# A change to a kernel

A Trainium2 kernel in raw Bass. Each change is traced through the code before it is run; then its result is given, and at the end why.

## The inputs

The reference program's inputs, by name, type and shape:

~~~text
x: float32 [1250, 512]
src: int32 [20000]
dst: int32 [20000]
edge_weight: float32 [20000]
node_vec1: float32 [1250, 1]
L0_gnn_W: float32 [512, 512]
L1_gnn_f_w1: float32 [64, 16]
L1_gnn_f_b1: float32 [16]
L1_gnn_f_w2: float32 [16, 16]
L1_gnn_f_b2: float32 [16]
L1_gnn_s1_w: float32 [4, 16, 512]
L1_gnn_s1_b: float32 [4, 512]
L1_gnn_b1_w: float32 [4, 16, 512]
L1_gnn_b1_b: float32 [4, 512]
L1_gnn_wq: float32 [4, 512, 512]
L1_gnn_bq: float32 [4, 512]
L1_gnn_wk: float32 [4, 512, 512]
L1_gnn_bk: float32 [4, 512]
L1_gnn_wv: float32 [4, 512, 512]
L1_gnn_bv: float32 [4, 512]
L1_gnn_wo: float32 [4, 512, 512]
L1_gnn_bo: float32 [4, 512]
L1_gnn_s2_w: float32 [4, 16, 512]
L1_gnn_s2_b: float32 [4, 512]
L1_gnn_b2_w: float32 [4, 16, 512]
L1_gnn_b2_b: float32 [4, 512]
L1_gnn_m_w1: float32 [4, 512, 512]
L1_gnn_m_b1: float32 [4, 512]
L1_gnn_m_w2: float32 [4, 512, 512]
L1_gnn_m_b2: float32 [4, 512]
L2_gnn_eps: float32 [1]
L2_gnn_W1: float32 [512, 512]
L2_gnn_b1: float32 [512]
L2_gnn_gamma1: float32 [512]
L2_gnn_beta1: float32 [512]
L2_gnn_W2: float32 [512, 512]
L2_gnn_b2: float32 [512]
L2_gnn_gamma2: float32 [512]
L2_gnn_beta2: float32 [512]
L3_gnn_Ws: float32 [8, 512, 64]
L3_gnn_Wb: float32 [8, 64]
L3_gnn_a_w: float32 [8, 128]
L3_gnn_a_b: float32 [8]
~~~

## The kernel

This version passes the check below. Parts that the changes do not touch are left out, as marked.

~~~python
from contextlib import ExitStack
import numpy as np
import concourse.bass as bass
from concourse import mybir
ALU = mybir.AluOpType
ACT = mybir.ActivationFunctionType
AX = mybir.AxisListType
F32 = mybir.dt.float32
F32R = mybir.dt.float32r
BF16 = mybir.dt.bfloat16
F16 = mybir.dt.float16
I32 = mybir.dt.int32
NODES, DIM, EDGES = 1250, 512, 20000
TILE = 125
TILES = NODES // TILE
ETILES = EDGES // TILE
SETS = 5
BAND = 32
BANDS = -(-NODES // BAND)
WIDE = BANDS * BAND
SPAN = 4
# ... lines 22 to 24 left out
CUTS = [(0, 512), (512, 1024), (1024, NODES)]
# ... lines 26 to 29 left out
HEADS3, HDIM3 = 8, 64
# ... lines 31 to 40 left out
def edge_layer(nc, fx, psum, src, dst, weight, count_rows, x, log_rows, w0, noise, f_w1, f_b1, f_w2, f_b2, bq, bk, b1):
    with ExitStack() as ctx:
        def sem(name):
            return ctx.enter_context(nc.semaphore(name))
# ... lines 45 to 48 left out
        cols = place("edge_columns", [128, 3, ETILES], F32)
# ... lines 50 to 121 left out
        stat_own = sem("stats_step")
# ... lines 123 to 125 left out
        def region(b):
            return psum[0:TILE, (b % 2) * 3 * BANK:(b % 2) * 3 * BANK + TILES * SPAN * BAND]
# ... lines 128 to 146 left out
        def _(sp):
# ... lines 148 to 154 left out
            sp.dma_start(fx.nodes[0:TILE], x.rearrange("(t p) d -> p t d", p=TILE)).then_inc(x_loaded, 16)
# ... lines 156 to 193 left out
        def _(dve):
# ... lines 195 to 220 left out
            for a in range(3):
                step(v.tensor_copy(cols[0:TILE, a, :], psum[0:TILE, a * BANK:a * BANK + ETILES]))
            w, r = cols[0:TILE, 2, :], rest[0:TILE]
# ... lines 224 to 257 left out
            def weights_of(b):
                dve.wait_ge(band_copied, b + 1)
                view = region(b).rearrange("p (j k d) -> p j k d", k=SPAN, d=BAND)[:, :, 1:SPAN, :]
                v.tensor_reduce(weight_src[0:TILE, :, b * BAND:(b + 1) * BAND], view.rearrange("p j k d -> p j d k"),
# ... lines 262 to 288 left out
            def condition_low(k):
                (a, z), rows = CUTS[k], slice(64, 96)
# ... lines 291 to 301 left out
            for b in range(BANDS):
                end, skew = load(dve, 1, b), load(dve, 2, b)
                with dve.Fori(begin, end) as n:
# ... lines 305 to 308 left out
                    for k in range(SETS):
                        dve.wait_ge(oh_free, n * SETS + (k + 1))
                        if k == 0:
                            v.tensor_tensor(plain, ids[0:TILE, b * BAND:(b + 1) * BAND].unsqueeze(1).broadcast_to([TILE, SETS, BAND]),
                                            cols[0:TILE, 1, bass.ds(t, SETS)].unsqueeze(2).broadcast_to([TILE, SETS, BAND]),
                                            ALU.is_equal).then_inc(band_half, 1)
                        v.tensor_scalar(onehot[0:TILE, k, :], ids[0:TILE, 0:NODES], cols[0:TILE, 0, bass.ds(t + k, 1)], None,
# ... lines 316 to 330 left out
                begin = end
# ... lines 332 to 334 left out
            for i in range(TILES + 1):
                if i < TILES:
                    here = fx.nodes[0:TILE, i, :]
# ... lines 338 to 342 left out
                    norm_stats(dve, fx, i % 2, here, stat_own, i + 1, var_ready)
                if i >= 1:
                    here = fx.nodes[0:TILE, i - 1, :]
# ... lines 346 to 348 left out
        def _(pe):
# ... lines 350 to 371 left out
            def product(b, n):
                at = n % 2
                for q in range(SETS):
                    pe.wait_ge(oh_ready, n * (SETS + 1) + (2 + q))
                    for k in range(TILES):
                        mm = pe.matmul(region(b)[:, k * 128:(k + 1) * 128], onehot[0:TILE, q, k * TILE:(k + 1) * TILE],
# ... lines 378 to 388 left out
            def inner_piece(k):
                a, z = CUTS[k]
# ... lines 391 to 393 left out
            def condition_piece(k):
                a, z = CUTS[k]
# ... lines 396 to 398 left out
            def edge_sum(q, c):
# ... lines 400 to 403 left out
                for k in range(TILES):
                    mm = pe.matmul(SUM_BANK[:, c * 128:c * 128 + n], fx.nodes[0:TILE, k, c * 128:(c + 1) * 128],
# ... lines 406 to 429 left out
            for b in range(BANDS):
                end = load(pe, 1, b)
# ... lines 432 to 435 left out
                with pe.Fori(begin, end) as n:
# ... lines 437 to 442 left out
                begin = end
# ... lines 444 to 453 left out
        def _(act):
            act.wait_ge(consts, 3)
            for k in range(SETS):
                nc.scalar.activation(kept[0:1, 0, k:k + 1], ones[0:1, 0:1], ACT.Copy).then_inc(oh_free, 1)
            act.wait_ge(ready, 1)
            def copy_unit(q, u):
# ... lines 460 to 463 left out
                nc.scalar.activation(kept[:, q % 2, 4 * u * TILE:4 * u * TILE + n], TURN_BANK[:, 0:n], ACT.Copy).then_inc(unturn, 1)
            def copy_sums(q):
                n = width(q)
                act.wait_ge(sums, CHUNKS * (q + 1))
                for c in range(CHUNKS):
                    nc.scalar.activation(sum_t[c][:, q * 128:q * 128 + n], SUM_BANK[:, c * 128:c * 128 + n], ACT.Copy).then_inc(sums_ready, 1)
# ... lines 470 to 475 left out
            def after_band(b):
# ... lines 477 to 481 left out
                if b in INNER_AT:
                    k = INNER_AT[b]
                    a, z = CUTS[k]
                    act.wait_ge(inner_prod, k + 1)
                    nc.scalar.activation(inner[:, a:z], TURN_BANK[0:COND, 0:z - a], ACT.Silu, bias=fb1[:, :]).then_inc(inner_ready, 1)
                if b in COND_AT:
                    k = COND_AT[b]
                    a, z = CUTS[k]
# ... lines 490 to 495 left out
            for b in range(BANDS):
                end = load(act, 1, b)
                act.wait_ge(oh_free, SETS * end + SETS)
                view = region(b).rearrange("p (j k d) -> p j k d", k=SPAN, d=BAND)
                nc.scalar.activation(count_src[0:TILE, :, b * BAND:(b + 1) * BAND], view[:, :, 0, :], ACT.Copy).then_inc(band_copied, 1)
# ... lines 501 to 519 left out
LAST_AT = WORK_AT + TILES * DIM * 4 + 640
# ... lines 521 to 525 left out
class LastWeights:
    def __init__(self, nc):
        place = packer(nc, WORK_AT + TILES * DIM * 4)
        self.bias_a = place("score_bias_row", [128, HEADS3], F32)
# ... lines 530 to 537 left out
class Fixed:
    def __init__(self, nc):
# ... lines 540 to 555 left out
        self.nodes = packer(nc, WORK_AT)("nodes", [128, TILES, DIM], F32)
        self.count_src = packer(nc, LOGS_AT)("counts", [128, TILES, WIDE], F32)
        self.count_dst = packer(nc, LOGS_AT)("counts_by_target", [128, TILES, WIDE], F32)
        self.before = packer(nc, HEADW_AT)("layer_input", [128, TILES, DIM], F32)
# ... lines 560 to 568 left out
def norm_stats(dve, fx, at, rows, own, own_value, var_ready):
    dve.bn_stats(fx.stats[0:TILE, at, :], rows).then_inc(own, 1)
# ... lines 571 to 580 left out
def three(pe, out, left, right, first, last):
    (lh, ll), (rh, rl) = left, right
    pe.matmul(out, lh, rh, start=first, stop=False, skip_group_check=True)
    pe.matmul(out, lh, rl, start=False, stop=False, skip_group_check=True)
    return pe.matmul(out, ll, rh, start=False, stop=last, skip_group_check=True)
def second_layer(nc, fx, psum, spill, count_rows, next_eps, wq, wk, wv, wo, m1, m2, bv, bo, b2, s1, sb1, t1, tb1, s2, sb2, t2, tb2):
    with ExitStack() as ctx:
        def sem(name):
            return ctx.enter_context(nc.semaphore(name))
# ... lines 590 to 594 left out
        for q, at in (("a", SLOT_A_AT), ("b", SLOT_B_AT)):
# ... lines 596 to 600 left out
            other_first.append([place(f"other_first_keys_{q}_{p}", [128, CUTS[0][1]], F32R) for p in ("high", "low")])
            place = packer(nc, at)
            queries.append([place(f"queries_{q}_{p}", [128, NODES], F32R) for p in ("high", "low")])
            keys.append([[place(f"keys_{q}_{k}_{p}", [128, z - a], F32R) for p in ("high", "low")] for k, (a, z) in enumerate(CUTS)])
# ... lines 605 to 616 left out
        other_last = [place(f"other_last_keys_{p}", [128, NODES - CUTS[2][0]], F32R) for p in ("high", "low")]
# ... lines 618 to 624 left out
        def sem(name):
            return ctx.enter_context(nc.semaphore("L1_" + name))
# ... lines 627 to 657 left out
        peaked = sem("peaked")
# ... lines 659 to 688 left out
        STEPS, LAG, DRAIN = TILES * HEADS1, 3, 2
# ... lines 690 to 694 left out
        def bank(n):
            return psum[:, n * BANK:(n + 1) * BANK]
# ... lines 697 to 702 left out
        def cols(t):
            return slice(t * TILE, (t + 1) * TILE)
# ... lines 705 to 712 left out
        def kept_rows(t):
            return early[0:TILE, t, :] if t < EARLY else fx.nodes[0:TILE, t, :]
# ... lines 715 to 726 left out
        def projected(b, h, c, part):
            w, cut = projection_of(h, c)
            return queries[scored_slot(b)][part][:, CUTS[cut][0]:CUTS[cut][1]] if w == 0 else keys_of(b, h, cut)[part][:, :]
# ... lines 730 to 737 left out
        def row_scores(dve, scores, i, T, scale):
# ... lines 739 to 742 left out
            dve.tensor_scalar(p[:, 1:2], p[:, 0:1], MASKED * 1e-5, -1.0, ALU.max, ALU.mult).then_inc(peaked, 1)
# ... lines 744 to 751 left out
        def _(sp):
# ... lines 753 to 778 left out
            def block_inputs(b):
# ... lines 780 to 789 left out
                for t0, t1_ in SPILLS:
                    sp.wait_ge(x_done, 10 * b + t1_)
                    for a, z in ROW_PARTS:
                        sp.dma_start(spill[b].rearrange("(t p) d -> p t d", p=TILE)[a:z, t0:t1_], fx.nodes[a:z, t0:t1_]).then_inc(x_spilled, 16)
# ... lines 794 to 797 left out
            for b in range(LAYERS1):
# ... lines 799 to 830 left out
                for k, t in enumerate(range(EARLY, TILES, 2)):
                    for a, z in ROW_PARTS:
                        sp.dma_start(fx.nodes[a:z, t:t + 2], kept[a:z, t:t + 2]).then_inc(x_back[k], 16)
# ... lines 834 to 849 left out
            first = spill[0].rearrange("(t p) d -> p t d", p=TILE)
            for k, (t0, t1_) in enumerate(SPILLS):
                for a, z in ROW_PARTS:
                    sp.dma_start(fx.before[a:z, t0:t1_], first[a:z, t0:t1_]).then_inc(x_back[k], 16)
# ... lines 854 to 857 left out
        def _(pool):
# ... lines 859 to 882 left out
            def between(bp):
                b = bp
                if b >= 0:
                    first, second = slot_weights[scored_slot(b)], slot_weights[attended_slot(b)]
# ... lines 887 to 894 left out
                    def with_second_bias(t):
# ... lines 896 to 898 left out
                        nc.gpsimd.tensor_tensor(fx.nodes[0:TILE, t, :], fx.nodes[0:TILE, t, :], slot_row[scored_slot(b)][0:TILE, :],
# ... lines 900 to 902 left out
                    for i in range(2):
                        split(b, 16 + i, first[0][:, i, :], first[1][:, i, :])
                    for t in range(EARLY, 6):
                        with_output_bias(t)
                    for i in range(2, 4):
                        split(b, 16 + i, first[0][:, i, :], first[1][:, i, :])
# ... lines 909 to 967 left out
        def _(pe):
            def modulation(b, ph, t):
# ... lines 970 to 973 left out
                for k in range(2):
                    mm = pe.matmul(bank(k)[0:TILE], fx.cond[:, cols(t)], sw[:, k, :], start=True, stop=True)
# ... lines 976 to 987 left out
            def rows_product(t, out, weights, split=None, attended=None):
                for c in range(CHUNKS):
# ... lines 990 to 993 left out
                    mm = three(pe, out[0:TILE], [p[:, c, cols(t)] for p in pair_y], [p[:, c, :] for p in weights],
# ... lines 995 to 1010 left out
            def output_rows(b, t):
                if t == 0:
                    pe.wait_ge(scored, 40 * b + 39)
                elif t == 4:
                    pe.wait_ge(o_done, 40 * b + 40)
                elif t >= 3:
# ... lines 1017 to 1024 left out
            def value_rows(b, t):
# ... lines 1026 to 1028 left out
                elif b > 0:
                    pe.wait_ge(h_rows, 20 * b)
                rows_product(t, bank(4 + t % 2), slot_weights[attended_slot(b)], 24 * b + 2 if t == 0 else None).then_inc(v_prod, 1)
            def project(b, h, c):
                w, cut = projection_of(h, c)
                a, z = CUTS[cut]
# ... lines 1035 to 1070 left out
            for b in range(LAYERS1):
                between(b - 1)
                def scores(h, i):
# ... lines 1074 to 1077 left out
                    elif i >= 2:
# ... lines 1079 to 1081 left out
                    for cut, (a, z) in enumerate(CUTS):
                        at = BANK * score_bank(h, i)
                        mm = three(pe, psum[0:TILE, at + a:at + z], [p[:, cols(i)] for p in queries[scored_slot(b)]],
                                   [p[:, :] for p in keys_of(b, h, cut)], True, True)
                    mm.then_inc(qk_done, 1)
                def weighted(h, i):
# ... lines 1088 to 1093 left out
                    elif T >= 1:
# ... lines 1095 to 1101 left out
                for h in range(HEADS1):
                    for i in range(TILES):
# ... lines 1104 to 1106 left out
                        if i >= LAG:
                            weighted(h, i - LAG)
                        elif h > 0:
                            weighted(h - 1, i - LAG + TILES)
                weighted(HEADS1 - 1, TILES - 3)
                pe.wait_ge(scored, 40 * b + 40)
                between_step(b, 0)
                weighted(HEADS1 - 1, TILES - 2)
                between_step(b, 1)
                weighted(HEADS1 - 1, TILES - 1)
            between(LAYERS1 - 1)
        @block.scalar
        def _(act):
            def turned_high(b, ph, t):
                act.wait_ge(y_turned, 20 * b + 10 * ph + t + 1)
                nc.scalar.activation(y_h[:, :, cols(t)], bank(4 * (t % 2) + 2)[:, 0:4 * TILE].rearrange("p (c n) -> p c n", c=4),
                                     ACT.Copy).then_inc(y_high, 1)
# ... lines 1124 to 1126 left out
            def condition_high(b):
# ... lines 1128 to 1131 left out
                nc.scalar.activation(sw[64:96], raw[:, :, :], ACT.Copy).then_inc(cond_own, 1)
                nc.scalar.activation(sw[0:32], raw[:, :, :], ACT.Copy).then_inc(cond_own, 1)
            def projected_high(b, h, c):
                w, cut = projection_of(h, c)
                wait_apart(act, fx, proj_prod, 24 * b + 6 * h + c + 1)
                nc.scalar.activation(projected(b, h, c, 0), bank(projection_bank(h, c))[:, 0:CUTS[cut][1] - CUTS[cut][0]], ACT.Identity,
                                     bias=fx.qkb[:, w, HEADS1 * b + h:HEADS1 * b + h + 1]).then_inc(proj_high, 1)
            def hidden_rows(b, k):
# ... lines 1140 to 1146 left out
                if half == 1:
                    act.wait_ge(h_rows, 20 * b + 4 * n + 4)
                    nc.scalar.activation(y_h[:, :, 250 * n:250 * n + 250], hidden[:, n % 2], ACT.Copy).then_inc(h_high, 1)
            def between_step(bp, s):
# ... lines 1151 to 1160 left out
                if b < LAYERS1:
# ... lines 1162 to 1164 left out
                    if 0 <= t < TILES:
# ... lines 1166 to 1168 left out
                        nc.scalar.activation(v_h[0:TILE, t, :], vf[0:TILE, t % 2, :], ACT.Copy).then_inc(v_high, 1)
                    t = s - AFTER - 4
                    if 0 <= t < TILES:
# ... lines 1172 to 1174 left out
                        nc.scalar.activation(vf[0:TILE, t % 2, :], bank(4 + t % 2)[0:TILE], ACT.Copy).then_inc(v_copied, 1)
# ... lines 1176 to 1182 left out
            for b in range(LAYERS1):
# ... lines 1184 to 1186 left out
                def attended_high(c):
                    act.wait_ge(proj_prod, 24 * b + 24)
                    act.wait_ge(o_done, 40 * b + 10 * c + 10)
                    nc.scalar.activation(y_h[:, c, :], attended[attended_slot(b)][:, c, :], ACT.Copy).then_inc(att_high, 1)
                def exponentials(h, i):
                    T = 40 * b + 10 * h + i
                    act.wait_ge(peaked, T + 1)
# ... lines 1194 to 1196 left out
                def high_part(h, i):
# ... lines 1198 to 1201 left out
                    nc.scalar.activation(parts[0:TILE, T % 2, 0:TILES, 0:TILE], by_tile(prob[0:TILE, T % 2, :]), ACT.Copy,
                                         scale=fx.mass[0:TILE, i, 2:3]).then_inc(part_high, 1)
                def attend(h, i):
                    T = 40 * b + 10 * h + i
                    act.wait_ge(pv_done, T + 1)
                    if h < HEADS1 - 1:
                        nc.scalar.activation(attended[attended_slot(b)][:, h, cols(i)], bank(weighted_bank(h, i))[:, 0:TILE], ACT.Copy).then_inc(o_done, 1)
                    else:
                        nc.scalar.activation(y_h[:, h, cols(i)], bank(weighted_bank(h, i))[:, 0:TILE], ACT.Copy).then_inc(att_high, 1)
                act.wait_ge(parts_clear, b + 2)
                for h in range(HEADS1):
                    more = h < HEADS1 - 1
                    for i in range(TILES):
                        if i >= 1:
                            high_part(h, i - 1)
                        elif h > 0:
# ... lines 1218 to 1225 left out
                        elif h > 0:
# ... lines 1227 to 1236 left out
        def _(dve):
            def stats(b, ph, t):
                L = 20 * b + 10 * ph + t
                norm_stats(dve, fx, t % 2, fx.nodes[0:TILE, t, :], stats_own, L + 1, var_ready)
# ... lines 1241 to 1245 left out
            def finish(b, ph, t):
# ... lines 1247 to 1254 left out
                dve.scalar_tensor_tensor(yr[0:TILE, t % 2, :], fx.nodes[0:TILE, t, :], fx.moments[0:TILE, t % 2, 0:1],
# ... lines 1256 to 1260 left out
            def turned_low(b, ph, t):
                dve.wait_ge(y_high, 20 * b + 10 * ph + t + 1)
                dve.tensor_tensor(y_l[:, :, cols(t)], bank(4 * (t % 2) + 2)[:, 0:4 * TILE].rearrange("p (c n) -> p c n", c=4),
                                  y_h[:, :, cols(t)].bitcast(F32), ALU.subtract).then_inc(y_low, 1)
            dve.memset(fx.peak[0:1, 0, 0:1], 0.0).then_inc(x_done, TILES)
            def projected_low(b, h, c):
                w, cut = projection_of(h, c)
                dve.wait_ge(proj_high, 24 * b + 6 * h + c + 1)
                dve.scalar_tensor_tensor(projected(b, h, c, 1), bank(projection_bank(h, c))[:, 0:CUTS[cut][1] - CUTS[cut][0]],
                                         fx.qkb[:, w, HEADS1 * b + h:HEADS1 * b + h + 1], projected(b, h, c, 0).bitcast(F32),
                                         ALU.add, ALU.subtract).then_inc(proj_low, 1)
            def joined(t):
                row = fx.nodes[0:TILE, t, :]
# ... lines 1274 to 1288 left out
            def joined_normed(t):
                L = 20 * LAYERS1 + t
                row = fx.nodes[0:TILE, t, :]
# ... lines 1292 to 1298 left out
            def between_step(bp, s):
                if norm_at(bp, s - 2):
                    finish(*norm_at(bp, s - 2))
                if bp >= 0 and s < TILES:
# ... lines 1303 to 1306 left out
                    dve.tensor_tensor(fx.nodes[0:TILE, s, :], output_bank(s)[0:TILE], kept_rows(s),
# ... lines 1308 to 1311 left out
                if bp >= 0 and s >= AFTER and s - AFTER < TILES:
# ... lines 1313 to 1315 left out
                    dve.tensor_tensor(fx.nodes[0:TILE, t, :], bank(4 * (t % 2) + 3)[0:TILE], fx.nodes[0:TILE, t, :],
                                      ALU.add).then_inc(x_done, 1)
                    dve.wait_ge(x_done, 10 * bp + 10 + t + 1)
                    if bp == LAYERS1 - 1:
                        joined(t)
# ... lines 1321 to 1339 left out
            for b in range(LAYERS1):
# ... lines 1341 to 1347 left out
                def last_attended_low(i):
                    T = 40 * b + 10 * (HEADS1 - 1) + i
                    dve.wait_ge(att_high, 13 * b + HEADS1 + i)
                    dve.tensor_tensor(y_l[:, HEADS1 - 1, cols(i)], bank(weighted_bank(HEADS1 - 1, i))[:, 0:TILE], y_h[:, HEADS1 - 1, cols(i)].bitcast(F32),
# ... lines 1352 to 1362 left out
                for h in range(HEADS1):
                    more = h < HEADS1 - 1
                    for i in range(TILES):
# ... lines 1366 to 1370 left out
                        elif h > 0:
# ... lines 1372 to 1380 left out
                        elif h > 0:
# ... lines 1382 to 1395 left out
def third_layer(nc, fx, lw, psum, count_rows, log_rows, w1, b1, g1, be1, w2, b2, g2, be2, ws, wb, a_w, a_b):
    with ExitStack() as ctx:
        def sem(name):
            return ctx.enter_context(nc.semaphore("L2_" + name))
# ... lines 1400 to 1408 left out
        weighted = place("score_vector_products", [128, DIM], F32)
        last_loaded, logs_loaded, blocks_loaded = sem("last_weights_loaded"), sem("logs_loaded"), sem("diagonal_blocks_loaded")
        score_own = sem("score_weights_step")
        w_loaded, stat_own, var_ready = sem("weights_loaded"), sem("stats_step"), sem("variance_ready")
# ... lines 1413 to 1416 left out
        def region(c):
            return psum[:, (c % 2) * 3 * BANK:(c % 2) * 3 * BANK + NODES]
        def bank(n):
            return psum[:, n * BANK:(n + 1) * BANK]
        block = ctx.enter_context(nc.Block())
        @block.sync
        def _(sp):
# ... lines 1424 to 1428 left out
            for c in range(CHUNKS):
                sp.dma_start(lw.w_sb[:, c, :].rearrange("p (h d) -> p h d", h=HEADS3),
                             ws[:, c * 128:(c + 1) * 128, :].rearrange("h p d -> p h d")).then_inc(last_loaded, 16)
            sp.dma_start(lw.row_b[:, :], wb.rearrange("(a h) d -> a (h d)", a=1).broadcast_to([128, DIM])).then_inc(last_loaded, 16)
            sp.dma_start(lw.bias_a[:, :], a_b.rearrange("(a h) -> a h", a=1).broadcast_to([128, HEADS3])).then_inc(last_loaded, 16)
            for k in range(2):
                sp.dma_start(lw.score_rows[:, k, :].rearrange("p (h d) -> p h d", h=HEADS3),
                             a_w[:, k * HDIM3:(k + 1) * HDIM3].unsqueeze(0).broadcast_to([128, HEADS3, HDIM3])).then_inc(last_loaded, 16)
# ... lines 1437 to 1449 left out
        def _(dve):
# ... lines 1451 to 1455 left out
            by_head = weighted[:, :].rearrange("p (h d) -> p h d", h=HEADS3)
            dve.wait_ge(last_loaded, 16 * (CHUNKS + 4))
            for k in range(2):
                own_heads = slice(k * HEADS3, (k + 1) * HEADS3)
                for c in range(CHUNKS):
                    score_step(dve.tensor_tensor(weighted[:, :], lw.w_sb[:, c, :], lw.score_rows[:, k, :], ALU.mult))
                    score_step(dve.tensor_reduce(lw.score_w[:, c, own_heads], by_head, AX.X, ALU.add))
                score_step(dve.tensor_tensor(weighted[:, :], lw.row_b[:, :], lw.score_rows[:, k, :], ALU.mult))
                score_step(dve.tensor_reduce(lw.score_b[:, own_heads], by_head, AX.X, ALU.add))
            score_step(dve.tensor_tensor(lw.score_b[:, 0:HEADS3], lw.score_b[:, 0:HEADS3], lw.bias_a[:, :], ALU.add))
            ways = 2 * HEADS3
            score_step(dve.tensor_scalar(lw.score_w[:, :, 0:HEADS3], lw.score_w[:, :, 0:HEADS3], BEND3, None, ALU.mult))
            score_step(dve.tensor_scalar(lw.score_b[:, 0:HEADS3], lw.score_b[:, 0:HEADS3], BEND3, None, ALU.mult))
# ... lines 1469 to 1475 left out
            for n in range(2 * CHUNKS):
# ... lines 1477 to 1480 left out
                for q, (a, z) in enumerate(((0, 500), (500, 1000), (1000, NODES))):
                    dve.bn_stats(stats[:, at, q, :], u[:, a:z]).then_inc(b_own, 1)
# ... lines 1483 to 1498 left out
            for i in range(TILES + 1):
                if i < TILES:
                    row = fx.nodes[0:TILE, i, :]
# ... lines 1502 to 1504 left out
                    norm_stats(dve, fx, i % 2, row, stat_own, i + 1, var_ready)
                if i >= 1:
                    row = fx.nodes[0:TILE, i - 1, :]
# ... lines 1508 to 1510 left out
        def _(act):
            for c in range(CHUNKS):
                act.wait_ge(prod, c + 1)
                nc.scalar.activation(plane[0][:, c, :], region(c), ACT.Copy).then_inc(copied, 1)
# ... lines 1515 to 1523 left out
            for n in range(2 * CHUNKS):
                k, j = n // CHUNKS, n % CHUNKS
                act.wait_ge(prod, CHUNKS + n + 1)
                nc.scalar.activation(plane[1 - k][:, j, :], region(n), ACT.Identity,
# ... lines 1528 to 1533 left out
        def _(pe):
            for c in range(CHUNKS):
                if c >= 2:
                    pe.wait_ge(copied, c - 1)
                for k in range(TILES):
                    for a, z in CUTS:
                        mm = pe.matmul(region(c)[:, a:z], fx.nodes[0:TILE, k, c * 128:(c + 1) * 128],
                                       counts[0:TILE, k, a:z], start=(k == 0), stop=(k == TILES - 1))
                mm.then_inc(prod, 1)
            for n in range(2 * CHUNKS):
                k, j = n // CHUNKS, n % CHUNKS
                if n == 0:
                    pe.wait_ge(w_loaded, 128)
                pe.wait_ge(copied, CHUNKS + n - 1)
                for c in range(CHUNKS):
                    if j == 0:
                        pe.wait_ge((copied, applied)[k], c + 1)
                    for a, z in CUTS:
                        mm = pe.matmul(region(n)[:, a:z], w[k][:, c, j * 128:(j + 1) * 128], plane[k][:, c, a:z],
                                       start=(c == 0), stop=(c == CHUNKS - 1))
                mm.then_inc(prod, 1)
            pe.wait_ge(applied, 2 * CHUNKS)
            for t in range(TILES):
                if t >= 2:
                    pe.wait_ge(added, t - 1)
                for c in range(CHUNKS):
                    mm = pe.transpose(bank(6 + t % 2)[0:TILE, c * 128:(c + 1) * 128], plane[0][:, c, t * TILE:(t + 1) * TILE],
                                      fx.ident[:, :])
                mm.then_inc(turned, 1)
def fourth_layer(nc, fx, lw, psum, out):
    with ExitStack() as ctx:
        def sem(name):
            return ctx.enter_context(nc.semaphore("L3_" + name))
        WAYS, AHEAD, HALF = 2 * HEADS3, 6, TILES // 2
        STEPS, WIDTH = TILES * HEADS3, HDIM3 + 1
        place = packer(nc, LOGS_AT)
        values = place("values_and_ones", [128, TILES, HEADS3, WIDTH], F32)
        pick = place("row_selector", [SPLIT_ROWS, WAYS, 128], F32R)
        row_pick = place("shift_row_selector", [TILES, TILES, 128], F32)
        rows = place("score_row_parts", [SPLIT_ROWS, NODES], F32R)
        fold = place("part_folder", [SPLIT_ROWS, WAYS], F32R)
        masked = place("masked_source_scores", [128, 2, BANK], F32)
        column = place("score_columns", [128, TILES, WAYS], F32)
        bend = place("source_bends", [128, TILES, HEADS3], F32)
        top = place("neighbour_peaks", [128, 2, TILES, 3], F32)
        fifth = place("peak_scores_fifth", [128, 2, TILES], F32)
        shift = place("target_shifts", [128, 2, TILES], F32)
        shift_t = place("target_shifts_turned", [TILES, TILE], F32)
        bias_col = place("score_bias_column", [SPLIT_ROWS, 2], F32)
        mass = place("output_masses", [128, 2, HALF], F32)
        inverse = place("output_inverses", [128, 2, HALF], F32)
        part = place("output_part", [128, 2, HALF, HDIM3], F32)
        row_stats = place("output_row_stats", [128, TILES, 2, 6], F32)
        row_moments = place("output_row_moments", [128, TILES, 2], F32)
        row_std = place("output_row_stds", [128, TILES], F32)
        row_rstd = place("output_row_scales", [128, TILES], F32)
        row_shift = place("output_row_shifts", [128, TILES], F32)
        x_t = packer(nc, TURNED_AT)("nodes_turned", [128, CHUNKS, NODES], F32)
        prob = packer(nc, TURNED_AT)("probabilities_turned", [128, 4, NODES], F32)
        shifts = packer(nc, TURNED_AT + PLANE)("target_shifts_spread", [128, 2, NODES], F32)
        offset = packer(nc, SLOT_A_AT + TILES * NODES * 4 + 16)("logs_and_shifts", [128, 2, NODES], F32)
        weighted = packer(nc, LAST_AT)("weighted_values_turned", [128, 2, NODES], F32)
        stored = sem("stored")
        turned, x_copied, picked, ones_set = sem("nodes_turned"), sem("turned_copied"), sem("selector_ready"), sem("ones_set")
        setup_prod, bias_ready = sem("set_up_products"), sem("bias_column_ready")
        rows_high, rows_ready = sem("score_rows_high"), sem("score_rows_ready")
        cols_ready = sem("score_columns_ready")
        v_prod, v_ready = sem("value_products"), sem("values_ready")
        source_spread, peaked = sem("source_scores_spread"), sem("neighbour_peaks")
        target_spread = sem("target_scores_spread")
# ... lines 1604 to 1610 stand in the diff
        normed_even, normed_odd = sem("even_rows_normed"), sem("odd_rows_normed")
        KEPT = (HEADS3 - 1) * HDIM3
        def bank(n):
            return psum[:, n * BANK:(n + 1) * BANK]
        def cols(t):
            return slice(t * TILE, (t + 1) * TILE)
        def half(k):
# ... lines 1618 to 1627 stand in the diff
        def _(sp):
            rows = out.rearrange("(t p) d -> p t d", p=TILE)
            for n in range(HALF):
                sp.wait_ge(normed_even, n + 1)
                sp.wait_ge(normed_odd, n + 1)
                for a, z in ROW_PARTS:
                    sp.dma_start(rows[a:z, 2 * n:2 * n + 2], fx.nodes[a:z, 2 * n:2 * n + 2]).then_inc(stored, 16)
            sp.wait_ge(stored, 16 * HALF * len(ROW_PARTS))
        @block.gpsimd
        def _(pool):
            pool.memset(values[:, :, :, HDIM3:WIDTH], 1.0).then_inc(ones_set, 1)
            def join(h, k):
                pool.wait_ge(parted, 2 * h + k + 1)
                at = fx.nodes[0:TILE, k * HALF:(k + 1) * HALF, h * HDIM3:(h + 1) * HDIM3]
                nc.gpsimd.tensor_tensor(at, at, part[0:TILE, k], ALU.add).then_inc(joined, 1)
            for T in range(STEPS):
                h, j = T // TILES, T % TILES
                if j == 0:
                    pool.wait_ge(piece_copied, 4 * h + 4)
                if T >= 2:
                    pool.wait_ge(scored, T - 1)
                nc.gpsimd.tensor_tensor(offset[0:TILE, T % 2, :], lw.logs[0:TILE, j, :], shifts[0:TILE, h % 2, :],
                                        ALU.add).then_inc(offset_ready, 1)
                if h >= 1 and j in (5, 6):
                    join(h - 1, j - 5)
            for k in range(2):
                join(HEADS3 - 1, k)
        @block.vector
        def _(dve):
            high, low = fx.ident[0:SPLIT_ROWS, 0:WAYS], fx.ident[0:SPLIT_ROWS, LOW_ROWS:SPLIT_ROWS]
            dve.tensor_tensor(fold[:, :], high, low, ALU.add).then_inc(picked, 1)
            dve.tensor_copy(row_pick[:, :, :], fx.ident[0:TILES, 0:TILES].unsqueeze(2).broadcast_to([TILES, TILES, 128])).then_inc(picked, 1)
            dve.wait_ge(picked, 2)
            dve.tensor_copy(pick[:, :, :], fold[:, :].bitcast(F32).unsqueeze(2).broadcast_to([SPLIT_ROWS, WAYS, 128])).then_inc(picked, 1)
            dve.wait_ge(setup_prod, 1)
            dve.tensor_copy(bias_col[:, :], bank(2)[0:SPLIT_ROWS, 0:2]).then_inc(bias_ready, 1)
            at = slice(LOW_ROWS, SPLIT_ROWS)
            dve.wait_ge(rows_high, 1)
            dve.scalar_tensor_tensor(rows[at, :], region(3)[at], bias_col[at, 0:1], rows[at, :].bitcast(F32),
                                     ALU.add, ALU.subtract).then_inc(rows_ready, 1)
            dve.wait_ge(setup_prod, 3)
            by_tile = bank(7)[0:TILE, 0:TILES * WAYS].rearrange("p (t k) -> p t k", k=WAYS)
            dve.tensor_copy(column[0:TILE, :, HEADS3:WAYS], by_tile[:, :, HEADS3:WAYS]).then_inc(cols_ready, 1)
            dve.tensor_scalar(column[0:TILE, :, 0:HEADS3], by_tile[:, :, 0:HEADS3], 1.0 / BEND3, None, ALU.mult).then_inc(cols_ready, 1)
            dve.wait_ge(cols_ready, 2)
            dve.tensor_scalar(bend[0:TILE], column[0:TILE, :, HEADS3:WAYS], -BEND3, None, ALU.mult).then_inc(cols_ready, 1)
            def peaks(h, n):
                k, t = n // TILES, n % TILES
                a, z = CUTS[k]
                N = PEAKS * h + n
                if t == 0:
                    dve.wait_ge(source_spread, 3 * h + k + 1)
                if N >= 2:
                    dve.wait_ge(peaked, N - 1)
                dve.tensor_tensor_reduce(masked[0:TILE, N % 2, 0:z - a], bank(6)[0:TILE, 0:z - a], lw.mask[0:TILE, t, a:z], 1.0,
                                         MASKED, ALU.add, ALU.max, top[0:TILE, h % 2, t, k:k + 1]).then_inc(peaked, 1)
            def shift_of(h):
                r, f, w = reach_of(h), fifth[0:TILE, h % 2, :], shift[0:TILE, h % 2, :]
                own = column[0:TILE, :, h:h + 1].rearrange("p t k -> p (t k)")
                dve.wait_ge(peaked, PEAKS * (h + 1))
                dve.tensor_reduce(r, top[0:TILE, h % 2], AX.X, ALU.max).then_inc(shift_own, 1)
                dve.wait_ge(shift_own, 4 * h + 1)
                dve.scalar_tensor_tensor(r, r, MASKED * 1e-5, own, ALU.max, ALU.add).then_inc(shift_own, 1)
                dve.wait_ge(shift_own, 4 * h + 2)
                dve.tensor_scalar(f, r, 0.2, None, ALU.mult).then_inc(shift_own, 1)
                dve.wait_ge(shift_own, 4 * h + 3)
                dve.scalar_tensor_tensor(r, r, 1.0, f, ALU.mult, ALU.max).then_inc(shift_own, 1)
                dve.wait_ge(shift_own, 4 * h + 4)
                dve.scalar_tensor_tensor(w, own, 0.2, r, ALU.mult, ALU.subtract).then_inc(shift_ready, 1)
            def value(t):
                dve.wait_ge(v_prod, t + 1)
# ... lines 1699 to 1705 stand in the diff
                dve.wait_ge(part_own, 2 * n + 1)
                dve.reciprocal(v, m).then_inc(part_own, 1)
                dve.wait_ge(part_own, 2 * n + 2)
                if h >= 1:
# ... lines 1710 to 1715 stand in the diff
                    for n in range(6 * t, 6 * t + 6):
                        peaks(0, n)
                    if t == HALF - 1:
                        shift_of(0)
                else:
                    for n in range(4 * (t - HALF), 4 * (t - HALF) + 4):
                        peaks(1, n)
                value(t)
            for T in range(STEPS):
                h, j = T // TILES, T % TILES
                dve.wait_ge(offset_ready, T + 1)
                if j == 0:
                    dve.wait_ge(target_spread, h + 1)
                if T >= 4:
                    dve.wait_ge(pv, T - 3)
                dve.scalar_tensor_tensor(prob[0:TILE, T % 4, :], region(3)[0:TILE], bend[0:TILE, j, h:h + 1],
                                         offset[0:TILE, T % 2, :], ALU.max, ALU.add).then_inc(scored, 1)
                if j == TILES - 6 and h < HEADS3 - 1:
                    shift_of(h + 1)
                if h >= 1 and j in (3, 4):
                    out_part(h - 1, j - 3)
                g, at = (T + AHEAD) // TILES + 1, (T + AHEAD) % TILES
# ... lines 1738 to 1746 stand in the diff
                dve.wait_ge(joined, 2 * HEADS3 - 1 + k)
                for t in range(k * HALF, (k + 1) * HALF):
                    dve.bn_stats(row_stats[0:TILE, t, 1, :], fx.nodes[0:TILE, t, KEPT:DIM]).then_inc(stat_own, 1)
                for t in range(k * HALF, (k + 1) * HALF):
                    dve.wait_ge(stat_own, TILES + t + 1)
                    dve.bn_aggr(row_moments[0:TILE, t, :], row_stats[0:TILE, t].rearrange("p q s -> p (q s)")).then_inc(var_ready, 1)
            for k in range(2):
                at = half(k)
                dve.wait_ge(std_ready, k + 1)
                dve.reciprocal(row_rstd[0:TILE, at], row_std[0:TILE, at]).then_inc(scale_own, 1)
                dve.wait_ge(scale_own, k + 1)
                dve.scalar_tensor_tensor(row_shift[0:TILE, at], row_moments[0:TILE, at, 0:1].rearrange("p t a -> p (t a)"), -1.0,
                                         row_rstd[0:TILE, at], ALU.mult, ALU.mult).then_inc(scale_ready, 1)
            for t in range(0, TILES, 2):
                row = fx.nodes[0:TILE, t, :]
                dve.tensor_scalar(row, row, row_moments[0:TILE, t, 0:1], row_rstd[0:TILE, t:t + 1],
                                  ALU.subtract, ALU.mult).then_inc(normed_even, 1)
        @block.scalar
        def _(act):
            for t in range(TILES):
                act.wait_ge(turned, t + 1)
                nc.scalar.activation(x_t[:, :, cols(t)], bank(6 + t % 2)[:, 0:4 * TILE].rearrange("p (c n) -> p c n", c=4),
                                     ACT.Copy).then_inc(x_copied, 1)
            act.wait_ge(bias_ready, 1)
            act.wait_ge(setup_prod, 2)
            nc.scalar.activation(rows[:, :], region(3)[0:SPLIT_ROWS], ACT.Identity, bias=bias_col[:, 0:1]).then_inc(rows_high, 1)
            def shift_turned(h):
                act.wait_ge(piece, 4 * h + 1)
                nc.scalar.activation(shift_t[:, :], bank(7)[0:TILES, 0:TILE], ACT.Copy, scale=UNIT3).then_inc(piece_copied, 1)
            def shift_piece(h, k):
                a, z = PIECES[k]
                act.wait_ge(piece, 4 * h + 2 + k)
                nc.scalar.activation(shifts[0:TILE, h % 2, a:z], bank(7)[0:TILE, 0:z - a], ACT.Copy).then_inc(piece_copied, 1)
            def copy_out(h):
# ... lines 1781 to 1787 stand in the diff
            act.wait_ge(v_ready, TILES)
            for T in range(STEPS):
                h, j = T // TILES, T % TILES
                act.wait_ge(scored, T + 1)
                nc.scalar.activation(prob[0:TILE, T % 4, :], prob[0:TILE, T % 4, :], ACT.Exp,
                                     bias=column[0:TILE, j, HEADS3 + h:HEADS3 + h + 1], scale=1.0 / UNIT3).then_inc(exped, 1)
                if j == 0 and h >= 1:
                    copy_out(h - 1)
                if h < HEADS3 - 1:
                    if j == 4:
                        shift_turned(h + 1)
                    if j in (5, 6, 7):
                        shift_piece(h + 1, j - 5)
            copy_out(HEADS3 - 1)
            for k in range(2):
                at = half(k)
                act.wait_ge(var_ready, HALF * (k + 1))
                nc.scalar.activation(row_std[0:TILE, at], row_moments[0:TILE, at, 1:2].rearrange("p t a -> p (t a)"), ACT.Sqrt,
                                     bias=fx.eps[0:TILE, :]).then_inc(std_ready, 1)
            for t in range(1, TILES, 2):
                row = fx.nodes[0:TILE, t, :]
                act.wait_ge(scale_ready, 1 + t // HALF)
                nc.scalar.activation(row, row, ACT.Identity, bias=row_shift[0:TILE, t:t + 1],
                                     scale=row_rstd[0:TILE, t:t + 1]).then_inc(normed_odd, 1)
        @block.tensor
        def _(pe):
            for t in range(TILES):
                if t >= 2:
                    pe.wait_ge(x_copied, t - 1)
                for c in range(CHUNKS):
                    mm = pe.transpose(bank(6 + t % 2)[:, cols(c)], fx.nodes[0:TILE, t, c * 128:(c + 1) * 128],
                                      fx.ident[0:TILE, 0:TILE])
                mm.then_inc(turned, 1)
            pe.matmul(bank(2)[0:SPLIT_ROWS, 0:2], lw.score_b[0:1, :], fx.ones[0:1, 0:2], start=True, stop=True).then_inc(setup_prod, 1)
            pe.wait_ge(x_copied, TILES)
            for c in range(CHUNKS):
                for a, z in CUTS:
                    mm = pe.matmul(region(3)[0:SPLIT_ROWS, a:z], lw.score_w[:, c, :], x_t[:, c, a:z], start=(c == 0), stop=(c == CHUNKS - 1))
            mm.then_inc(setup_prod, 1)
            def value(t):
                if t >= 2:
                    pe.wait_ge(v_ready, t - 1)
                for c in range(CHUNKS):
                    mm = pe.matmul(bank(t % 2)[0:TILE], x_t[:, c, cols(t)], lw.w_sb[:, c, :], start=(c == 0),
                                   stop=(c == CHUNKS - 1))
                mm.then_inc(v_prod, 1)
            def spread_sources(h, k):
                if h > 0 or k > 0:
                    pe.wait_ge(peaked, PEAKS * h + TILES * k)
                a, z = CUTS[k]
                pe.matmul(bank(6)[:, 0:z - a], pick[:, HEADS3 + h, :], rows[:, a:z], start=True, stop=True).then_inc(source_spread, 1)
            def spread_targets(h):
                if h >= 1:
                    pe.wait_ge(scored, TILES * h)
                for a, z in CUTS:
                    mm = pe.matmul(region(3)[:, a:z], pick[:, h, :], rows[:, a:z], start=True, stop=True)
                mm.then_inc(target_spread, 1)
            def shift_turned(h):
                if h == 0:
                    pe.wait_ge(cols_ready, 2)
                elif h == 1:
                    pe.wait_ge(piece_copied, 4)
                else:
                    pe.wait_ge(parted, 2 * h - 2)
                pe.wait_ge(shift_ready, h + 1)
                pe.transpose(bank(7)[0:TILES, 0:TILE], shift[0:TILE, h % 2, :], fx.ident[0:TILE, 0:TILE]).then_inc(piece, 1)
            def shift_piece(h, k):
                a, z = PIECES[k]
                pe.wait_ge(piece_copied, 4 * h + 1 + k)
                for t in range(a // TILE, z // TILE):
                    mm = pe.matmul(bank(7)[:, t * TILE - a:(t + 1) * TILE - a], row_pick[:, t, :], shift_t[:, :],
# ... lines 1859 to 1871 stand in the diff
                h, j = T // TILES, T % TILES
                pe.wait_ge(exped, T + 1)
                if j == 0 and h >= 1:
                    pe.wait_ge(out_copied, h)
                for a, z in CUTS:
                    mm = pe.matmul(region(0)[0:WIDTH, a:z], values[0:TILE, j, h, :], prob[0:TILE, T % 4, a:z],
                                   start=(j == 0), stop=(j == TILES - 1))
                mm.then_inc(pv, 1)
            value(0)
            pe.wait_ge(picked, 3)
            pe.wait_ge(rows_ready, 1)
            for t in range(TILES):
                mm = pe.matmul(bank(7)[0:TILE, t * WAYS:(t + 1) * WAYS], rows[:, cols(t)], fold[:, :], start=True, stop=True)
            mm.then_inc(setup_prod, 1)
            spread_sources(0, 0)
            spread_targets(0)
            pe.wait_ge(bias_ready, 1)
            for t in range(1, TILES):
                if t in (2, 4, 5, 8):
                    n = (2, 4, 5, 8).index(t) + 1
                    spread_sources(n // 3, n % 3)
                value(t)
                if t == 6:
                    shift_turned(0)
                if t in (7, 8, 9):
                    shift_piece(0, t - 7)
            pe.wait_ge(v_ready, TILES)
            pe.wait_ge(ones_set, 1)
            for T in range(STEPS):
                h, j = T // TILES, T % TILES
                if j == 0 and h >= 1:
                    spread_targets(h)
                g, at = (T + AHEAD) // TILES + 1, (T + AHEAD) % TILES
                if g < HEADS3 and at in (0, 3, 6):
                    spread_sources(g, at // 3)
                if h < HEADS3 - 1:
                    if j == 4:
                        shift_turned(h + 1)
                    if j in (5, 6, 7):
                        shift_piece(h + 1, j - 5)
                if T >= 1:
                    weigh(T - 1)
                if h >= 1 and j in (2, 3):
                    turn_back(h - 1, j - 2)
            weigh(STEPS - 1)
            for k in range(2):
                turn_back(HEADS3 - 1, k)
_INS = ("x", "src", "dst", "edge_weight", "node_vec1", "L0_gnn_W", "L1_gnn_f_w1", "L1_gnn_f_b1", "L1_gnn_f_w2",
        "L1_gnn_f_b2", "L1_gnn_s1_w", "L1_gnn_s1_b", "L1_gnn_b1_w", "L1_gnn_b1_b", "L1_gnn_wq", "L1_gnn_bq", "L1_gnn_wk",
        "L1_gnn_bk", "L1_gnn_wv", "L1_gnn_bv", "L1_gnn_wo", "L1_gnn_bo", "L1_gnn_s2_w", "L1_gnn_s2_b", "L1_gnn_b2_w",
        "L1_gnn_b2_b", "L1_gnn_m_w1", "L1_gnn_m_b1", "L1_gnn_m_w2", "L1_gnn_m_b2", "L2_gnn_eps", "L2_gnn_W1", "L2_gnn_b1",
        "L2_gnn_gamma1", "L2_gnn_beta1", "L2_gnn_W2", "L2_gnn_b2", "L2_gnn_gamma2", "L2_gnn_beta2", "L3_gnn_Ws", "L3_gnn_Wb",
        "L3_gnn_a_w", "L3_gnn_a_b")
def graph_network(nc, t, out):
    fx = Fixed(nc)
    lw = LastWeights(nc)
    psum = nc.alloc_psum_tensor("psum", [128, 8 * BANK], F32)
    spill = nc.dram_tensor("block_inputs_kept", [LAYERS1, NODES, DIM], F32, kind="Internal").ap()
    count_rows = nc.dram_tensor("counts_kept", [WIDE, NODES], F32, kind="Internal").ap()
    log_rows = nc.dram_tensor("logs_kept", [NODES, NODES], F32, kind="Internal").ap()
    def l1(name):
        return t["L1_gnn_" + name]
    def l2(name):
# ... lines 1935 to 1957 left out
~~~

## The check

Each version is built for the chip and then run in the instruction-level simulator with its race detector on. The run must end, and the outputs must be finite and agree with the reference within bounds. A version can fail by a data race, a semaphore race, a deadlock, NaN or inf, wrong values, a read of memory that it has not written, or a refusal by the build. The simulator fills memory that was never written with NaN and refuses most reads of bytes that still belong to an earlier tile.

## Change 1, to the kernel above

~~~diff
--- before.py
+++ after.py
@@ -1604,7 +1604,7 @@
         shift_own, shift_ready = sem("shift_step"), sem("shifts_ready")
         piece, piece_copied = sem("spread_pieces"), sem("spread_pieces_copied")
         offset_ready, scored, exped, pv = sem("offsets_ready"), sem("scored"), sem("exped"), sem("weighted")
-        out_copied, back = sem("weighted_copied"), sem("weighted_turned_back")
+        out_copied, last_copied, back = sem("weighted_copied"), sem("last_weighted_copied"), sem("weighted_turned_back")
         part_own, parted, joined = sem("part_or_row_scale_step"), sem("parts_ready"), sem("nodes_joined")
         stat_own, var_ready, std_ready = sem("stats_step"), sem("variance_ready"), sem("std_ready")
         scale_own, scale_ready = sem("row_scale_step"), sem("row_scales_ready")
@@ -1618,10 +1618,13 @@
             return slice(k * HALF, (k + 1) * HALF)
         def region(n):
             return psum[:, n * BANK:n * BANK + NODES]
+        def back_bank(h, k):
+            return bank(6 if (h, k) == (HEADS3 - 1, 1) else 7)
         def reach_of(h):
             return psum[0:TILE, 6 * BANK - (h % 2 + 1) * 16:6 * BANK - (h % 2 + 1) * 16 + TILES]
         PIECES = ((0, 500), (500, 1000), (1000, NODES))
         PEAKS = 3 * TILES
+        STATS_AT = {6: (0, 1), 7: (1, 3), 8: (3, HALF)}
         PEAKS_AT = (0, 4, 7, 10, 14, 17, 20, 23, 26, 28, PEAKS)
         block = ctx.enter_context(nc.Block())
         @block.sync
@@ -1699,7 +1702,7 @@
                 dve.tensor_tensor(values[0:TILE, t, :, 0:HDIM3], bank(t % 2)[0:TILE].rearrange("p (h d) -> p h d", d=HDIM3),
                                   lw.row_b[0:TILE, :].rearrange("p (h d) -> p h d", d=HDIM3), ALU.add).then_inc(v_ready, 1)
             def out_part(h, k):
-                view = bank(7)[0:TILE, 0:HALF * WIDTH].rearrange("p (t d) -> p t d", d=WIDTH)
+                view = back_bank(h, k)[0:TILE, 0:HALF * WIDTH].rearrange("p (t d) -> p t d", d=WIDTH)
                 m, v, n = mass[0:TILE, k, :], inverse[0:TILE, k, :], 2 * h + k
                 dve.wait_ge(back, n + 1)
                 dve.tensor_scalar(m, view[:, :, HDIM3:WIDTH].rearrange("p t d -> p (t d)"), 1e-30, None, ALU.max).then_inc(part_own, 1)
@@ -1710,6 +1713,10 @@
                     dve.wait_ge(joined, n - 1)
                 dve.tensor_tensor(part[0:TILE, k], view[:, :, 0:HDIM3], v.unsqueeze(2).broadcast_to([TILE, HALF, HDIM3]),
                                   ALU.mult).then_inc(parted, 1)
+            def kept_stats(first, end):
+                dve.wait_ge(joined, 2 * HEADS3 - 3 + first // HALF)
+                for t in range(first, end):
+                    dve.bn_stats(row_stats[0:TILE, t, 0, :], fx.nodes[0:TILE, t, 0:KEPT]).then_inc(stat_own, 1)
             dve.wait_ge(cols_ready, 3)
             for t in range(TILES):
                 if t < HALF:
@@ -1738,9 +1745,11 @@
                 if g < HEADS3:
                     for n in range(PEAKS_AT[at], PEAKS_AT[at + 1]):
                         peaks(g, n)
-            dve.wait_ge(joined, 2 * HEADS3 - 2)
-            for t in range(TILES):
-                dve.bn_stats(row_stats[0:TILE, t, 0, :], fx.nodes[0:TILE, t, 0:KEPT]).then_inc(stat_own, 1)
+                if h == HEADS3 - 1 and j in STATS_AT:
+                    kept_stats(*STATS_AT[j])
+            kept_stats(HALF, TILES)
+            dve.wait_ge(pv, STEPS)
+            dve.tensor_copy(weighted[0:WIDTH, (HEADS3 - 1) % 2, NODES // 2:], region(0)[0:WIDTH, NODES // 2:]).then_inc(last_copied, 1)
             for k in range(2):
                 out_part(HEADS3 - 1, k)
             for k in range(2):
@@ -1781,7 +1790,8 @@
                 act.wait_ge(pv, TILES * (h + 1))
                 if h >= 2:
                     act.wait_ge(back, 2 * h - 2)
-                nc.scalar.activation(weighted[0:WIDTH, h % 2, :], region(0)[0:WIDTH], ACT.Copy).then_inc(out_copied, 1)
+                n = NODES if h < HEADS3 - 1 else NODES // 2
+                nc.scalar.activation(weighted[0:WIDTH, h % 2, 0:n], region(0)[0:WIDTH, 0:n], ACT.Copy).then_inc(out_copied, 1)
             shift_turned(0)
             for k in range(3):
                 shift_piece(0, k)
@@ -1859,13 +1869,17 @@
                                    start=True, stop=True)
                 mm.then_inc(piece, 1)
             def turn_back(h, k):
-                pe.wait_ge(out_copied, h + 1)
+                if (h, k) == (HEADS3 - 1, 1):
+                    pe.wait_ge(last_copied, 1)
+                    pe.wait_ge(peaked, PEAKS * HEADS3)
+                else:
+                    pe.wait_ge(out_copied, h + 1)
                 if k == 0:
                     pe.wait_ge(piece_copied, 4 * min(h + 2, HEADS3))
-                else:
+                elif h < HEADS3 - 1:
                     pe.wait_ge(parted, 2 * h + 1)
                 for t in range(HALF):
-                    mm = pe.transpose(bank(7)[0:TILE, t * WIDTH:(t + 1) * WIDTH], weighted[0:WIDTH, h % 2, cols(k * HALF + t)],
+                    mm = pe.transpose(back_bank(h, k)[0:TILE, t * WIDTH:(t + 1) * WIDTH], weighted[0:WIDTH, h % 2, cols(k * HALF + t)],
                                       fx.ident[0:WIDTH, 0:WIDTH])
                 mm.then_inc(back, 1)
             def weigh(T):
~~~

### Trace

**Step 1. Hunks in order.**
- Semaphore line: adds `last_copied`.
- Helpers: adds `back_bank(h, k)`, which is bank 6 for (7, 1) and bank 7 otherwise, and `STATS_AT`, which maps j = 6, 7, 8 to rows 0, 1–2, 3–4.
- `out_part`: reads `back_bank(h, k)`.
- `kept_stats(first, end)`: new; waits `joined`, writes `row_stats[.., t, 0, :]`, increments `stat_own`.
- DVE loop and tail: part of the statistics moves into head 7. A DVE `tensor_copy` of `region(0)[0:65, 625:]` into `weighted` slot 1 is added, incrementing `last_copied`.
- ACT `copy_out`: for h = 7 it copies only columns 0:625.
- PE `turn_back`: (7, 1) waits `last_copied` and `peaked`, drops the `out_copied` and `parted` waits, and writes bank 6.

**Step 2. Numbers.** HEADS3 = 8, TILES = 10, HALF = 5, STEPS = 80, WIDTH = 65. `CUTS` ends its pieces at 512 and 1024, the bank edges for 512 fp32 per bank. `region(0)` is therefore bank 0 (0–511), bank 1 (512–1023) and bank 2 (1024–1249). `PEAKS` = 30.

**Step 3. Moved statistics: is each row's input complete?** At T = 76 (h = 7, j = 6), `kept_stats(0, 1)` waits for `joined` ≥ 16 − 3 + 0 = 13. The pool increments once per `join`, and the 13th is `join(6, 0)`, which finishes columns 384:448 of rows 0–4. `KEPT` = 448, so the read `0:KEPT` takes in exactly heads 0–6. At j = 7 and 8, first // 5 is 0 again, giving 13 for rows 1–4. The tail call `kept_stats(5, 10)` waits for 14, which is `join(6, 1)`. Later joins of head 7 write 448:512, disjoint bytes. Every row waits for its own half.

**Step 4. Can the wait inside the loop block?** `join(6, 0)` follows the pool's T = 75 and needs `parted` ≥ 13, from DVE's `out_part(6, 0)` at T = 73. The pool's T = 75 needs `scored` ≥ 74. DVE has already issued both when it reaches its T = 76 statistics. `join(6, 1)` follows the pool's T = 76, needing `scored` ≥ 75 and `parted` 14 from T = 74. No cycle forms.

**Step 5. `stat_own` values.** Kept increments are 1 + 2 + 2 + 5 = 10, all before the second set. The aggregation waits `TILES + t + 1` = 11 … 20 count the second set as before. Only DVE increments this semaphore, so no other engine can fill the count.

**Step 6. Slot reuse of `weighted`.** Slot 7 % 2 = 1 was last used by h = 5, read by `turn_back(5, 0)` and `(5, 1)`, which bring `back` to 12. ACT waits `back` ≥ 2·7 − 2 = 12. Does DVE's new write have such a wait? The added line has only `pv`, but DVE passed `dve.wait_ge(back, n + 1)` with n = 11 in `out_part(5, 1)` at T = 64. That is the same value 12, so the earlier reads are finished. ACT writes columns 0:625 and DVE 625:1250, which do not overlap.

**Step 7. Who reads which half.** `turn_back(7, 0)` reads `cols(0..4)` = 0:625 after `out_copied` ≥ 8, which is ACT's half. `turn_back(7, 1)` reads `cols(5..9)` = 625:1250 after `last_copied` ≥ 1, which is DVE's half. All bytes read have a writer and a wait. Both copies cover partitions 0:65, and the copy is an fp32 VectorE read from PSUM into SBUF, which is legal.

**Step 8. Bank 6 for the last half.** Its earlier users are PE's `spread_sources` and DVE's `peaks`. `pe.wait_ge(peaked, PEAKS * HEADS3)` waits for 240, the total of 8 × 30 peak passes, so the last DVE read is over. Dropping `parted` ≥ 15 lets PE write bank 6 while DVE reads bank 7 in `out_part(7, 0)`; those are different banks. DVE reads bank 6 in `out_part(7, 1)` only after `back` ≥ 16. Sound.

**Step 9. Bank 7 for `turn_back(7, 0)`.** The last reader is `out_part(6, 1)` at T = 74. `out_copied` 8 follows `pv` 80, `exped` 80 and `scored` 80, the last of which DVE increments after T = 74. The semaphore chain through `part_own` and DVE's own later waits (`joined` ≥ 13, which needs `parted` 13, and in the tail `joined` ≥ 14, which needs `parted` 14) deserves care: `scored` 80 comes from a later instruction on the strict-FIFO vector queue, and this relation is untouched by the change.

**Step 10. The two copies out of `region(0)`.** Old code had ACT alone read all 1250 columns. Now there are two readers:
- ACT: `act.wait_ge(pv, TILES * (h + 1))`, with h = 7, is `pv` ≥ 80, then a read of `region(0)[0:65, 0:625]`: bank 0 in full and columns 512–624 of bank 1.
- DVE: `dve.wait_ge(pv, STEPS)` is also `pv` ≥ 80, then a read of `region(0)[0:65, 625:1250]`: columns 625–1023 of bank 1 and 1024–1249 of bank 2.

Does anything order them? ACT's other wait is `back` ≥ 12, long met. DVE's preceding wait is `joined` ≥ 14, which does not depend on ACT's last copy. DVE does not wait for `out_copied`, and ACT does not wait for `last_copied`. Both start on the same increment.

They share bank 1 on partitions 0–64, quadrants 0, 1 and 2. The columns are disjoint and both are reads, so is it harmless? The Trainium skill's PSUM page says no: any two engines in one bank and quadrant at once collide, reads against reads and disjoint columns included, with wrong data for the readers.

Might timing keep them apart? ACT reaches column 512 late in its stream, while DVE reads bank 1 first. That depends on start latencies, and no semaphore enforces it.

**Step 11. Does the kernel elsewhere order such reads?** In the edge layer ACT reads plane 0 of `region(b)` into `count_src`, and DVE's `weights_of` begins with `dve.wait_ge(band_copied, b + 1)` before reading other planes of the same banks. Source columns and destinations differ there, so that wait keeps two readers apart. The new pair has no counterpart. A cut at a bank edge would be disjoint by bank; 625 lies inside bank 1.

**Step 12. Weighing.** Statistics, slot reuse, bank 6 and the counts all close. The values would be right on a machine without bank conflicts, and no wait forms a cycle. The one remaining fault is the unordered pair of reads of PSUM bank 1 by ACT and DVE after `pv` reaches 80. The forecast is that the race check reports a PSUM bank conflict there; the remaining doubt is whether the simulator counts two reads.

Verdict before the run: it fails with a data race (chance of passing: 14 in 100).

### Result

The version failed with a data race.

~~~text
PsumBankConflict: PSUM bank conflict (core 0): Activation READ(psum) and the earlier DVE READ(psum) both use PSUM bank 1, partitions 0-31, and nothing orders them: the earlier instruction is DVE instruction #3060 and engine Activation is only synchronized with DVE instructions through #3054.
Prior Instruction I-33664 : DVE TensorCopy wait:S[L3_weighted]>=80 out=[dt.float32@weighted_values_turned_32465_set+1875:[[2500, 65], [1, 625]]] in=[dt.float32@psum_set+625:[[4096, 65], [1, 625]]]  update:S[L3_last_weighted_copied]++1
Current Instruction I-33995 : ACT Activation wait:S[L3_weighted_turned_back]>=12 out=[dt.float32@weighted_values_turned_32465_set+1250:[[2500, 65], [1, 625]]] in=[dt.float32@psum_set:[[4096, 65], [1, 625]], 0, 1, 0] func=ActivationFunctionType.Copy  update:S[L3_weighted_copied]++1
~~~

## Trying a fix

Step 10 found this fault. I-33664 is DVE's copy from `psum_set+625`; I-33995 is ACT's of 0:625, ordered only through DVE #3054, before #3060. Both read bank 1. Cutting at 1024 leaves banks 0–1 to ACT and bank 2 to DVE.

~~~diff
--- before.py
+++ after.py
@@ -1750,5 +1750,5 @@
             kept_stats(HALF, TILES)
             dve.wait_ge(pv, STEPS)
-            dve.tensor_copy(weighted[0:WIDTH, (HEADS3 - 1) % 2, NODES // 2:], region(0)[0:WIDTH, NODES // 2:]).then_inc(last_copied, 1)
+            dve.tensor_copy(weighted[0:WIDTH, (HEADS3 - 1) % 2, CUTS[2][0]:], region(0)[0:WIDTH, CUTS[2][0]:]).then_inc(last_copied, 1)
             for k in range(2):
                 out_part(HEADS3 - 1, k)
@@ -1791,5 +1791,5 @@
                 if h >= 2:
                     act.wait_ge(back, 2 * h - 2)
-                n = NODES if h < HEADS3 - 1 else NODES // 2
+                n = NODES if h < HEADS3 - 1 else CUTS[2][0]
                 nc.scalar.activation(weighted[0:WIDTH, h % 2, 0:n], region(0)[0:WIDTH, 0:n], ACT.Copy).then_inc(out_copied, 1)
             shift_turned(0)
~~~

The two copies now share no bank, and 0:1024 with 1024:1250 still covers every column. `turn_back(7, 1)` now also reads ACT's columns 625:1024, but `turn_back(7, 0)` has already made PE wait for `out_copied` ≥ 8. No count changes. The remaining risk is a fault in the bank 6 or moved statistics lines that the first report hid; steps 3 to 8 close those, so it weighs little. Chance of passing: 90 in 100.

The patched version passed the check.

The pass confirms that the bank 1 pair was the race the check stopped on, and that nothing else in the change trips it; no chip ran the patched version. The patch cures the fault: the copies share no bank. It gives up the even split, since columns 625–1023 return to ACT and DVE keeps 226, and `turn_back(7, 0)` now waits for 1024 columns. No printed line repeats the slip.

## Why change 1 failed

The deciding rule is in the Trainium skill's page on PSUM: two engines in one bank × quadrant at once collide, reads and disjoint columns included. Before the change ACT alone copied all 1250 columns of head 7, so these reads had no partner.

A chip could be harmed too: that page reports `PSUM_COLLISION` and mostly wrong data for the readers. Whether these two streams really meet in bank 1 depends on start times; not run.

The trace in hindsight. Step 10 decided it, and step 2 gave the bank edges. The result settles the doubt left in step 12: the checker does count two reads.

Step 8 is false in "Its earlier users are PE's `spread_sources` and DVE's `peaks`": the set-up transposes and ACT's `x_t` copies also use `bank(6 + t % 2)`; `pe.wait_ge(x_copied, TILES)` closes those. The forecast leaned on that step; its conclusion holds for the patched version.

Step 9 closed on "this relation is untouched by the change", which is no proof. The printed code has one: the pool's `join(6, 1)` waits `parted` ≥ 14 before its T = 77 offset, and DVE's last score waits for `offset_ready` 80, so `scored` 80 implies that `out_part(6, 1)` is finished.

To carry over. When one engine's PSUM copy is split between ScalarE and VectorE behind the same wait, compute the cut against the 512-column fp32 bank edges: disjoint columns do not suffice, and read against read in one bank and quadrant also needs an order.
